# A change to a kernel

A Trainium2 kernel in raw Bass. Each change is traced through the code before it is run; then its result is given, and at the end why.

## The inputs

From the reference program:

~~~python
kernel_name = 'mk_decoder_postln_d1_seqx_r4_f8de18'
~~~

The reference program's inputs, by name, type and shape:

~~~text
x: float32 [8, 256, 256]
ctx_1024: float32 [8, 256, 256]
L0_attn_qkv_w: float32 [256, 768]
L0_attn_c1: float32 []
L0_attn_c2: float32 []
L0_attn_conv1_w: float32 [4, 1, 3]
L0_attn_gn_g: float32 [4]
L0_attn_gn_b: float32 [4]
L0_attn_conv2_w: float32 [1, 4, 3]
L0_attn_conv2_b: float32 [1]
L0_attn_ch_w1: float32 [256, 64]
L0_attn_ch_b1: float32 [64]
L0_attn_ch_w2: float32 [64, 256]
L0_attn_ch_b2: float32 [256]
L0_attn_proj_w: float32 [256, 256]
L0_attn_proj_b: float32 [256]
L0_xattn_Wq: float32 [256, 256]
L0_xattn_Wk: float32 [256, 256]
L0_xattn_Wv: float32 [256, 256]
L0_xattn_Wo: float32 [256, 256]
L0_xattn_W1: float32 [256, 256]
L0_xattn_b1: float32 [256]
L0_xattn_W2: float32 [256, 256]
L0_xattn_b2: float32 [256]
L0_xattn_ln1_g: float32 [256]
L0_xattn_ln1_b: float32 [256]
L0_xattn_ln2_g: float32 [256]
L0_xattn_ln2_b: float32 [256]
L0_ffn_in_proj_w: float32 [768, 256]
L0_ffn_in_proj_b: float32 [768]
L0_ffn_out_proj_w: float32 [256, 256]
L0_ffn_out_proj_b: float32 [256]
L0_ffn_ln1_g: float32 [256]
L0_ffn_ln1_b: float32 [256]
L0_ffn_ln2_g: float32 [256]
L0_ffn_ln2_b: float32 [256]
L0_ffn_w_group: float32 [256, 4]
L0_ffn_b_group: float32 [4]
L0_ffn_w_expert: float32 [4, 256, 2]
L0_ffn_b_expert: float32 [4, 2]
L0_ffn_w1: float32 [8, 256, 512]
L0_ffn_b1: float32 [8, 512]
L0_ffn_w2: float32 [8, 512, 256]
L0_ffn_b2: float32 [8, 256]
~~~

## The kernel

This version passes the check below. Parts that the changes do not touch are left out, as marked.

~~~python
from contextlib import ExitStack
import concourse.bass as bass
from concourse import mybir
F32 = mybir.dt.float32
F32R = mybir.dt.float32r
I32 = mybir.dt.int32
ALU = mybir.AluOpType
ACT = mybir.ActivationFunctionType
AX = mybir.AxisListType
P = 128
B, S, D = 8, 256, 256
T = S // P
C = D // P
NT = B * T
H, HD = 16, 16
HC = H // C
G, EPG = 4, 2
E = G * EPG
F = 512
FC = F // P
CH4 = 4
R = D // 4
EPS = 1e-5
PAIRS = B // 2
TILES = NT + E - 1
ROW = 2 * D
# ... lines 27 to 35 left out
def build(nc, I, out):
# ... lines 37 to 42 left out
    xc_d = scratch("xc_d", (B * S, ROW))
    outer = ExitStack()
    with outer:
        def sbo(name, shape, dt=F32):
            return outer.enter_context(nc.sbuf_tensor(name, shape, dt))
        ident = sbo("ident", [P, P])
        logit = sbo("logit", [P, NT, 12])
        stat = sbo("stat", [P, NT, 5])
        wtok = sbo("wtok", [P, T, B])
        xsum = sbo("xsum", [P, C, B])
        chan = sbo("chan", [P, C, B])
        nhalf = sbo("nhalf", [P, NT])
        bank = [outer.enter_context(nc.psum_tensor(f"bank{i}", [P, 512], F32)) for i in range(4)]
        pW = [outer.enter_context(nc.psum_tensor(f"wide{i}", [P, 1024], F32)) for i in range(2)]
        for wide in pW:
# ... lines 58 to 70 stand in the diff
        def sem(name):
            own.append(nc.alloc_semaphore(name=name))
            return own[-1]
        def next_stage():
            nc.clear_and_free_semaphores(list(own))
            own.clear()
# ... lines 77 to 87 stand in the diff
def plain(pe, out, left, right, start=True, stop=True):
    n = len(left)
    last = None
    for c in range(n):
        last = pe.matmul(out, left[c], right[c], start=(start and c == 0), stop=(stop and c == n - 1))
    return last
def product(pe, out, left, right, start=True, stop=True):
    n = len(left)
    last = None
    for c in range(n):
        (lh, ll), (rh, rl) = left[c], right[c]
        pe.matmul(out, lh, rh, start=(start and c == 0), stop=False)
        pe.matmul(out, lh, rl, start=False, stop=False)
        last = pe.matmul(out, ll, rh, start=False, stop=(stop and c == n - 1))
    return last
class Chain:
    def __init__(self, eng, semaphore, per=0, i=0, base=0):
        self.eng, self.sem, self.per, self.i, self.base, self.n = eng, semaphore, per, i, base, 0
    def __call__(self, ins):
        self.n += 1
        ins.then_inc(self.sem, 1)
        self.eng.wait_ge(self.sem, self.i * self.per + self.base + self.n)
def gate_stage(nc, I, sem, ident, nhalf, stat, xsum, chan, wtok, dw, ahead, pT, pD, pS, vT_d):
    with ExitStack() as ctx:
        def sb(name, shape, dt=F32):
            return ctx.enter_context(nc.sbuf_tensor("g_" + name, shape, dt))
# ... lines 114 to 126 left out
        gw = {n: sb(n, s) for n, s in dict(c1w=[32, 3], c2w=[32, 3], gg=[32, 1], gb=[32, 1], cb=[8, 1],
                                           w1=[P, C, R], b1=[R, 1], w2=[R, D], b2=[P, C]).items()}
        pairm = sb("pairm", [32, 32])
        selb = sb("selb", [32, B])
        selq = sb("selq", [32, B])
        t16 = [sb(f"t{i}", [P, NT]) for i in range(5)]
        arep = sb("arep", [P, T, B, CH4])
        apad = sb("apad", [32, S + 2])
        hpad = sb("hpad", [32, S + 2])
        y32 = [sb(f"y{i}", [32, S]) for i in range(6)]
        bn32, mv32 = sb("bn32", [32, 6]), sb("mv32", [32, 2])
        s32 = [sb(f"s32_{i}", [32, 1]) for i in range(8)]
        a8 = [sb(f"a8_{i}", [B, S]) for i in range(7)]
        c8 = [sb(f"c8_{i}", [B, 1]) for i in range(3)]
        hid = sb("hid", [R, B])
        hid0 = sb("hid0", [R, B])
        ze = [sb(f"ze{i}", [P, C, B]) for i in range(3)]
# ... lines 144 to 150 stand in the diff
        qk_mm, qk_st, v_mm, v_sb, v_out = lane("qk_mm"), lane("qk_st"), lane("v_mm"), lane("v_sb"), lane("v_out")
        chd, chd2 = sems("chain_stats chain_gates")
        arep_ok, a_tr, st_ok, gm_mm, dev_ok, gv_mm, var_ok, rstd_ok, y_ok, y_mm = sems(
            "arep_ok a_tr st_ok gm_mm dev_ok gv_mm var_ok rstd_ok y_ok y_mm")
        sg_in, sg_ex, sm_in, sm_ex, wt_ok, wt_tr, hid_mm, hid_ok, ch_mm, ch_in, ch_ex = sems(
            "sg_in sg_ex sm_in sm_ex wt_ok wt_tr hid_mm hid_ok ch_mm ch_in ch_ex")
        pX = pS[2:4]
        STAT_STEPS = 8
        block = ctx.enter_context(nc.Block())
        @block.sync
        def _(sp):
            sp.dma_start(w[:, :, :], I["qkv"].rearrange("(c p) n -> p c n", p=P)).then_inc(w_in, 16)
            with sp.Fori(0, PAIRS) as i:
                for l in range(2):
                    sp.wait_ge(x_tr[l], i + 1)
                    sp.dma_start(x[l][:, :, :], I["x"][bass.ds(2 * i + l, 1), :, :].rearrange(
                        "b (t p) d -> p (b t) d", p=P)).then_inc(x_in[l], 16)
            sp.dma_start(c12[:, :], I["c12"].partition_broadcast(P)).then_inc(small_in, 16)
            for n in ("c1w", "c2w", "gg", "gb", "cb", "b1", "w2", "b2"):
                sp.dma_start(gw[n][:, :], I["g_" + n]).then_inc(small_in, 16)
            sp.dma_start(gw["w1"][:, :, :], I["g_w1"].rearrange("(c p) n -> p c n", p=P)).then_inc(small_in, 16)
            for n in ORDER:
                if n not in (W_O, W_OB):
                    sp.dma_start(dw[:, n, :, :], I["wall"][n].rearrange("(c p) n -> p c n", p=P)).then_inc(dw_in, 16)
                    continue
                for c in range(C):
                    for g in range(2):
                        p0 = 64 * g + 32 * c
                        sp.dma_start(dw[p0:p0 + 32, n, :, :],
                                     I["wall"][n].rearrange("(c k g p) n -> c g p k n", c=C, k=C, g=2)[c, g]
                                     ).then_inc(dw_in, 16)
            for l in range(2):
                sp.dma_start(ahead["cin"][l][:, :, :], I["ctx"][l].rearrange("(t p) d -> p t d", p=P)).then_inc(ahead_in, 16)
                sp.dma_start(ahead["x"][l][:, :, :], I["x"][l].rearrange("(t p) d -> p t d", p=P)).then_inc(ahead_in, 16)
            sp.dma_start(ahead["pos"][:, :, :], I["pe"].rearrange("(t p) d -> p t d", p=P)).then_inc(ahead_in, 16)
# ... lines 186 to 196 stand in the diff
        def _(pool):
            pool.memset(nhalf[:, :], -0.5).then_inc(mask0, 1)
            pool.memset(ident[:, :], 0.0).then_inc(mask0, 1)
            pool.memset(pairm[:, :], 0.5).then_inc(mask0, 1)
            pool.memset(selb[:, :], 1.0).then_inc(mask0, 1)
            pool.memset(selq[:, :], 0.25).then_inc(mask0, 1)
            pool.wait_ge(mask0, 5)
            pool.affine_select(out=ident[:, :], in_=ident[:, :], compare_op=ALU.not_equal, fill=1.0, base=0,
                               pattern=[[-1, P]], channel_multiplier=1).then_inc(masks, 1)
            pm = pairm[:, :].rearrange("p (g c) -> p g c", c=2)
            pool.affine_select(out=pm, in_=pm, compare_op=ALU.is_ge, fill=0.0, base=0,
                               pattern=[[-2, 16], [0, 2]], channel_multiplier=1).then_inc(masks, 1)
            for m in (selb, selq):
# ... lines 210 to 218 left out
            pool.tensor_tensor(s32[3][:, :], s32[2][:, :], nhalf[0:32, 0:1], ALU.pow).then_inc(rstd_ok, 1)
        @block.tensor
        def _(pe):
# ... lines 222 to 227 left out
            def turn(i, l):
                pe.wait_ge(x_in[l], 16 * (i + 1))
                pe.wait_ge(x_lo[l], i + 1)
                for c in range(C):
                    for t in range(T):
                        last = pe.transpose(pX[l][:, c * S + t * P:c * S + (t + 1) * P],
                                            x[l][:, t, c * P:(c + 1) * P], ident[:, :])
                last.then_inc(x_tr[l], 1)
            def products(i, l):
# ... lines 237 to 239 left out
                for t in range(T):
                    last = product(pe, (pD[l], pT[l])[t][:, :],
# ... lines 242 to 263 left out
            for c in range(C):
                last = pe.matmul(pS[2][0:R, 0:B], gw["w1"][:, c, :], xsum[:, c, :], start=(c == 0), stop=(c == C - 1))
# ... lines 266 to 272 left out
            for t in range(T):
                last = pe.transpose(pT[0][0:32, t * P:(t + 1) * P],
                                    arep[:, t, :, :].rearrange("p b c -> p (b c)"), ident[:, :])
# ... lines 276 to 281 left out
            pe.matmul(pT[1][0:B, 0:S], selb[:, :], y32[5][:, :], start=True, stop=False)
            pe.matmul(pT[1][0:B, 0:S], selq[:, :], apad[:, 1:S + 1], start=False, stop=True).then_inc(y_mm, 1)
            pe.wait_ge(wt_ok, 1)
            for t in range(T):
                last = pe.transpose(pS[1][:, t * B:(t + 1) * B], a8[6][:, t * P:(t + 1) * P], ident[0:B, 0:B])
            last.then_inc(wt_tr, 1)
        @block.scalar
        def _(act):
# ... lines 290 to 292 left out
            act.wait_ge(w_in, 16)
# ... lines 294 to 322 left out
        def _(dve):
# ... lines 324 to 326 left out
            dve.wait_ge(w_in, 16)
# ... lines 328 to 335 left out
            def statistics(i, l, chain):
                qk = (pD[l], pT[l])
# ... lines 338 to 393 left out
            step(dve.tensor_scalar(hid0[:, :], pS[2][0:R, 0:B], 1.0 / S, gw["b1"][:, 0:1], MM, AD))
            dve.tensor_scalar(hid[:, :], hid0[:, :], 0.0, None, ALU.max).then_inc(hid_ok, 1)
            dve.wait_ge(a_tr, 1)
            step(dve.tensor_copy(apad[:, 1:S + 1], pT[0][0:32, 0:S]))
            w1, w2 = gw["c1w"], gw["c2w"]
            step(dve.tensor_scalar(y32[0][:, :], apad[:, 0:S], w1[:, 0:1], None, MM))
            step(dve.scalar_tensor_tensor(y32[1][:, :], apad[:, 1:S + 1], w1[:, 1:2], y32[0][:, :], MM, AD))
            step(dve.scalar_tensor_tensor(y32[2][:, :], apad[:, 2:S + 2], w1[:, 2:3], y32[1][:, :], MM, AD))
# ... lines 402 to 422 left out
            for c in range(C):
                last = dve.tensor_scalar(ze[0][:, c, :], pS[3][:, c * B:(c + 1) * B], gw["b2"][:, c:c + 1], None, AD)
            last.then_inc(ch_in, 1)
            dve.wait_ge(ch_ex, 1)
            step(dve.tensor_scalar(halves(ze[2]), halves(ze[1]), 1.0, None, AD))
            step(dve.reciprocal(halves(chan), halves(ze[2])))
            dve.wait_ge(y_mm, 1)
            dve.tensor_scalar(a8[0][:, :], pT[1][0:B, 0:S], gw["cb"][:, 0:1], None, AD).then_inc(sg_in, 1)
            dve.wait_ge(sg_ex, 1)
            step(dve.tensor_scalar(a8[2][:, :], a8[1][:, :], 1.0, None, AD))
            step(dve.reciprocal(a8[3][:, :], a8[2][:, :]))
            dve.tensor_reduce(c8[0][:, :], a8[3][:, :], AX.X, ALU.max, negate=True).then_inc(sm_in, 1)
            dve.wait_ge(sm_ex, 1)
            step(dve.reciprocal(c8[2][:, :], c8[1][:, :]))
# ... lines 437 to 442 stand in the diff
HALVES = 2
HB = HC // HALVES
FIRST, MIDDLE, LAST, TAIL = 16, 27, 10, 4
ROUNDS = (H // 4) * T
SWAP = ROUNDS
END = 2 * ROUNDS
AT_PE = {
    "own": {0: 5.75, 1: 9.25, 2: 12.1, 3: 13.35, 4: 16.2},
    "tail": {0: 0, 2: 0},
    "middle": {0: 0, 2: 0, 3: 0, 6: 1, 8: 3, 9: 4.25, 11: 6.25, 12: 7, 16: 14.95, 18: 16.95, 19: 16.95, 21: 16.95, 22: 16.95, 24: 16.95, 25: 16.95},
    "last": {0: 0, 2: 0.25, 3: 1.25, 6: 7.75, 8: 15},
    "first": {0: 2.5, 2: 3.75, 3: 4.25, 4: 5.5, 5: 6.5, 6: 8, 7: 10.75, 10: 15, 12: 16.45, 13: 16.7},
}
# ... lines 456 to 476 left out
AT_SP = {
    "own": {0: 0.5, 1: 12.75},
    "tail": {},
    "middle": {4: 0, 20: 15.2, 23: 16.7, 26: 16.95},
    "last": {5: 8},
    "first": {5: 8.45, 14: 15.2},
}
class Events:
    def __init__(self, semaphore, n, unit=1):
        self.s, self.n, self.unit = semaphore, n, unit
    def at(self, i, k):
        return (i * self.n + (k + 1)) * self.unit + 1
def opened(eng, *lanes):
# ... lines 490 to 505 stand in the diff
        Ex = both("E", [P, T, 4, S])
        va = both("va", [P, T, H, 2 * HD])
        cu = sb("cu", [P, QUADS, S])
        nmax = both("nmax", [P, T, H])
        mrow = sb("mrow", [HC, HALVES, 2, S], F32R)
        rsum = both("rsum", [P, T, H])
        x1, x2, x4, q, ao = (both(n, [P, T, D]) for n in "x1 x2 x4 q ao".split())
        th, thv, tx, vT = (both(n, [P, C, S]) for n in "th thv tx vT".split())
        bn, mv = both("bn", [P, T, 6]), both("mv", [P, T, 2])
        var, rstd = both("var", [P, T]), both("rstd", [P, T])
        tick = sb("tick", [P, 1])
        def one(name):
            return sem("a_" + name)
        def lane(name, n, unit=1):
            return [Events(sem(f"a_{name}{l}"), n, unit) for l in range(2)]
        def lanes(names, n):
            return [lane(name, n) for name in names.split()]
        ones_ok, w1_in, bias_ok = (one(n) for n in "ones_ok w1_in bias_ok".split())
# ... lines 524 to 541 left out
        block = ctx.enter_context(nc.Block())
# ... lines 543 to 580 left out
        def _(sp):
            opened(sp, cin_in, x_in, vT_in, x4_w, x5_w, *q_r, *k_r, *max_r)
            def load_cin(i, l):
                sp.dma_start(cin[l][:, :, :], I["ctx"][2 * i + l:2 * i + l + 1, :, :].rearrange(
                    "b (t p) d -> p (b t) d", p=P)).then_inc(cin_in[l].s, 16)
            def load_x(i, l):
                sp.dma_start(x[l][:, :, :], I["x"][2 * i + l:2 * i + l + 1, :, :].rearrange(
# ... lines 588 to 630 left out
            def middle(i, l, n):
# ... lines 632 to 640 left out
                elif n == 23:
                    stack_q(i, l, 1)
                elif n == 26:
                    sp.wait_ge(x4f_ok[l].s, x4f_ok[l].at(i, 0))
                    sp.dma_start(xc_d[(2 * i + l) * S:(2 * i + l + 1) * S, D:ROW].rearrange("(t p) d -> p t d", p=P),
                                 x1[l][:, :, :]).then_inc(x4_w[l].s, 16)
            def last(i, l, n):
                if n == 5:
                    sp.wait_ge(ln1[l].s, ln1[l].at(i, 1))
                    sp.dma_start(xc_d[(2 * i + l) * S:(2 * i + l + 1) * S, 0:D].rearrange("(t p) d -> p t d", p=P),
                                 x2[l][:, :, :]).then_inc(x5_w[l].s, 16)
            for l in range(2):
                sp.sem_inc(cin_in[l].s, 16)
# ... lines 654 to 661 stand in the diff
        @block.gpsimd
        def _(pool):
            opened(pool, cin_ok, xb_ok, rs_ok, q_ok, x1b_ok, x2b_ok, x4b_ok, x4f_ok)
            ones = Chain(pool, ones_ok)
            def set_ones(l):
                for r0 in (32, 96):
                    ones(pool.memset(K[l][r0:r0 + 32, :, :].bitcast(F32), 1.0))
                ones(pool.memset(va[l][:, :, :, :], 1.0))
            def row(r):
                return rows[:, r, :].unsqueeze(1).to_broadcast([P, T, D])
            def full(t):
                return t[:, :, :]
            def power(i, l, k):
                pool.wait_ge(var_ok[l].s, var_ok[l].at(i, k))
                pool.tensor_tensor(rstd[l][:, :], var[l][:, :], nhalf[:, 0:T], ALU.pow).then_inc(rs_ok[l].s, 1)
# ... lines 677 to 683 left out
            def first(i, l, n):
                if n == 0:
                    pool.wait_ge(cin_in[l].s, cin_in[l].at(i, 0))
                    pool.tensor_tensor(full(cin[l]), full(cin[l]), full(pos), AD).then_inc(cin_ok[l].s, 1)
# ... lines 688 to 694 left out
                elif n == 9:
                    pool.wait_ge(ln_x1[l].s, ln_x1[l].at(i, 0))
                    pool.wait_ge(mm_o[l].s, mm_o[l].at(i, -1))
                    pool.tensor_tensor(full(q[l]), full(x1[l]), full(pos), AD).then_inc(q_ok[l].s, 1)
# ... lines 699 to 719 left out
        def _(pe):
# ... lines 721 to 723 left out
            def turn(l, src, done):
                for c in range(C):
                    for t in range(T):
                        last = pe.transpose(pT[l][:, c * S + t * P:c * S + (t + 1) * P],
                                            src[l][:, t, c * P:(c + 1) * P], ident[:, :])
                last.then_inc(done[l].s, 1)
            def residual(l, bank):
                pe.matmul(bank[:, :], ident[:, :], halves(q[l]), start=True, stop=False)
            def by_token(l, src, w, bank, t, start=True):
                return plain(pe, bank[:, t * D:(t + 1) * D], [src[l][:, c, tok(t)] for c in range(C)],
                             [dw[:, w, c, :] for c in range(C)], start, start or t == T - 1)
            def bias(n, bank):
                pe.matmul(bank[:, :], bsplit[:, n, :], chunk_r[:, :], start=True, stop=False)
            def by_feature(l, w, bank, m, start=True):
                return plain(pe, bank[:, m * S:(m + 1) * S], [dw[:, w, c, tok(m)] for c in range(C)],
                             [th[l][:, c, :] for c in range(C)], start, start or m == C - 1)
            def values(i, l, a, g):
                pe.wait_ge(ex.s, ex.at(i, number(l, a) + 2 * g + 1))
                bank = (pT, pD)[g % 2][l]
# ... lines 743 to 753 left out
                    pe.wait_ge(va_b[l].s, va_b[l].at(i, 0))
                for kt in range(T):
                    for h in range(4):
                        last = pe.matmul(bank[32 * h:32 * h + 32, 0:S], va[l][:, kt, HC * (h // 2) + 2 * g + h % 2, :],
                                         Ex[g % 2][:, kt, h, :], start=(kt == 0), stop=(kt == T - 1))
                last.then_inc(av.s, 1)
            def scores(r, left, right, rows, l, done):
                jj, t = divmod(r, T)
                for e in range(2):
                    for c in range(C):
                        part_ = slice(64 * c, 64 * c + rows)
                        s = 2 * jj + e
                        last = pe.matmul(pW[r % 2][:, c * 512 + e * S:c * 512 + (e + 1) * S], left[l][part_, s, tok(t)],
                                         right[l][part_, s, :], start=True, stop=True)
# ... lines 768 to 774 stand in the diff
                    pe.wait_ge(q_r[c][l].s, q_r[c][l].at(i, a))
                for r in range(ROUNDS):
                    n = number(l, a) + r
                    if r < 2:
                        pe.wait_ge(ex.s, ex.at(i, max(n - 2, -1)))
                    else:
                        pe.wait_ge(mx.s, mx.at(i, n - 2))
                    scores(r, Q, K, QK_ROWS, l, s1)
                    beside(1 + r)
                for r in range(ROUNDS):
                    n = number(l, a) + r
                    if r % (ROUNDS // HALVES) == 0:
                        h = r // (ROUNDS // HALVES)
                        pe.wait_ge(max_r[h][l].s, max_r[h][l].at(i, a))
# ... lines 789 to 799 left out
            def turn_maxima(i, l, a, h):
# ... lines 801 to 807 left out
                for t in range(T):
                    last = pe.transpose(pT[l][0:HC, h * S + t * P:h * S + (t + 1) * P],
                                        nmax[l][:, t, h * HC:(h + 1) * HC], ident[:, :])
                last.then_inc(mx_tr[l].s, 1)
            def tail(i, l, a, n):
                if n == 0:
                    values(i, l, a, QUADS - 1)
                elif n == 2:
                    pe.wait_ge(cu_ok[l].s, cu_ok[l].at(i, (a + 1) * QUADS - 1))
                    for t in range(T):
                        bank = (pT, pD)[t][l]
                        for g in range(QUADS):
                            last = pe.transpose(bank[:, g * P:(g + 1) * P], cu[:, g, tok(t)], ident[:, :])
                    last.then_inc(cx_tr[l].s, 1)
            def first(i, l, n):
                if n == 0:
                    pe.wait_ge(cin_ok[l].s, cin_ok[l].at(i, 0))
                    pe.wait_ge(hi_ao[l].s, hi_ao[l].at(i, -1))
                    turn(l, cin, tr_cin)
# ... lines 827 to 832 left out
                elif n == 4:
                    by_token(l, th, W_V, pT[l], 0)
                elif n == 5:
                    by_token(l, th, W_V, pT[l], 1).then_inc(mm_v[l].s, 1)
# ... lines 837 to 854 left out
            def middle(i, l, n):
# ... lines 856 to 874 left out
                elif n == 11:
                    pe.wait_ge(x2b_ok[l].s, x2b_ok[l].at(i, 0))
                    residual(l, pT[l])
                    pe.wait_ge(hi_r[l].s, hi_r[l].at(i, 0))
                    by_token(l, th, W_2, pT[l], 0, False)
                elif n == 12:
                    by_token(l, th, W_2, pT[l], 1, False).then_inc(mm_w2[l].s, 1)
# ... lines 882 to 890 left out
                elif n == 21:
                    bias(1, pT[l])
                    by_feature(l, W_QB, pT[l], 0, False)
                elif n == 22:
                    by_feature(l, W_QB, pT[l], 1, False).then_inc(mm_q[l].s, 1)
# ... lines 896 to 900 left out
            def last(i, l, n):
# ... lines 902 to 916 left out
                elif n == 8:
# ... lines 918 to 920 left out
                    for t in range(T):
                        last_ = plain(pe, pD[l][:, t * 12:(t + 1) * 12], [tx[l][:, c, tok(t)] for c in range(C)],
                                      [wr[:, c, :] for c in range(C)])
# ... lines 924 to 926 left out
        def _(act):
            opened(act, hi_cin, hi_v, v_sb, hi_q, hi_x2, hi_r, hi_x4, hi_x5, hi_ao, k_hi, q_hi, mx_hi)
            act.sem_inc(ex.s, 1)
            def turned(l, dst, done):
                act.activation(halves(dst[l]), pT[l][:, :], ACT.Copy).then_inc(done[l].s, 1)
# ... lines 932 to 937 left out
            def attention(i, l, a, beside):
                for p in range(1 + SWAP):
                    beside(p)
                for r in range(ROUNDS):
# ... lines 942 to 946 left out
                    act.activation(Ex[g % 2][:, kt, :, :], pW[r % 2][:, :].rearrange("p (h s) -> p h s", h=4),
                                   ACT.Exp, scale=HD ** -0.5).then_inc(ex.s, 1)
                    beside(1 + SWAP + r)
            def own(i, l, a, h):
# ... lines 951 to 955 left out
                act.activation(mrow[:, h, 0, :], pT[l][0:HC, h * S:(h + 1) * S], ACT.Copy).then_inc(mx_hi[l].s, 1)
            def tail(i, l, a, n):
                pass
            def first(i, l, n):
                if n == 1:
# ... lines 961 to 965 left out
                    for c in range(C):
                        last_ = act.activation(thv[l][:, c, :], vT[l][:, c, :], ACT.Copy,
                                               scale=chan[:, c, 2 * i + l:2 * i + l + 1])
# ... lines 969 to 973 left out
                elif n == 5:
                    act.wait_ge(mm_v[l].s, mm_v[l].at(i, 0))
                    act.activation(va[l][:, :, :, 0:HD],
                                   pT[l][:, :].rearrange("p (t h d) -> p t h d", t=T, h=H), ACT.Copy
# ... lines 978 to 984 left out
            def middle(i, l, n):
# ... lines 986 to 1002 left out
                elif n == 23:
                    heads_hi(i, l, 0, pT, mm_q, q_r, 1, q_hi)
            def last(i, l, n):
                if n == 1:
                    act.wait_ge(tr_ao[l].s, tr_ao[l].at(i, 1))
                    act.wait_ge(mm_v[l].s, mm_v[l].at(i, 1))
                    turned(l, th, hi_ao)
                elif n == 7:
                    act.wait_ge(tr_x2[l].s, tr_x2[l].at(i, 1))
                    act.wait_ge(mm_r[l].s, mm_r[l].at(i, -1))
                    turned(l, tx, hi_x5)
            walk(act, AT_ACT, attention, own, tail, first, middle, last)
        @block.vector
        def _(dve):
            opened(dve, p_rd, ln_x1, cen_w, ln2, ln3, va_b, lg_ok, cen_o, ln1, k_lo0, k_lo, q_lo0, q_lo, cx_ok, var_ok,
                   mx_lo, cu_ok)
            dve.sem_inc(mx.s, 1)
# ... lines 1020 to 1026 stand in the diff
            dve.scalar_tensor_tensor(flat_s, flat_s.bitcast(F32), part[:, 0:1], flat_b, MM, AD).then_inc(bias_ok, 1)
            chain = Chain(dve, dch)
            def heads_lo(i, l, x_, bank, hi, a, lo0, lo):
                dve.wait_ge(hi[l].s, hi[l].at(i, a))
                for c in range(C):
                    last = dve.tensor_tensor(stage[l][:, x_, c, 1, :], bank[l][:, c * S:(c + 1) * S],
                                             stage[l][:, x_, c, 0, :].bitcast(F32), SU)
                    last.then_inc((lo0, lo)[c][l].s, 1)
            def moments(i, l, y):
                for t in range(T):
                    last = dve.bn_stats(bn[l][:, t, :], y(t))
                chain(last)
                dve.memset(tick[:, :], 0.0)
                for t in range(T):
# ... lines 1041 to 1046 left out
            def normed(i, l, bank, gain, done, k):
                moments(i, l, lambda t: bank[l][:, t * D:(t + 1) * D])
                for t in range(T):
                    last = dve.scalar_tensor_tensor(x2[l][:, t, :], bank[l][:, t * D:(t + 1) * D], mv[l][:, t, 0:1],
                                                    rows[:, gain, :], SU, MM)
                last.then_inc(done[l].s, 1)
                dve.wait_ge(done[l].s, done[l].at(i, k))
            def scaled(i, l, k, y, done, bias=None, out=None):
                dve.wait_ge(rs_ok[l].s, rs_ok[l].at(i, k))
                for t in range(T):
# ... lines 1057 to 1059 left out
                    elif bias is not None:
                        last = dve.scalar_tensor_tensor(y[l][:, t, :], y[l][:, t, :], rstd[l][:, t:t + 1],
                                                        rows[:, bias, :], MM, AD)
# ... lines 1063 to 1066 left out
            def attention(i, l, a, beside):
                beside(0)
                for r in range(ROUNDS):
                    jj, t = divmod(r, T)
                    dve.wait_ge(s1.s, s1.at(i, number(l, a) + r))
                    dve.tensor_reduce(nmax[l][:, t, :].rearrange("p (h c q e) -> p h q c e", h=HALVES, c=C, q=2)[
                                          :, jj // 2, jj % 2, :, :],
                                      pW[r % 2][:, :].rearrange("p (c e s) -> p c e s", c=C, e=2),
# ... lines 1075 to 1083 left out
            def maxima_lo(i, l, a, h):
                dve.wait_ge(mx_hi[l].s, mx_hi[l].at(i, 2 * a + h))
                dve.tensor_tensor(mrow[:, h, 1, :], pT[l][0:HC, h * S:(h + 1) * S],
                                  mrow[:, h, 0, :].bitcast(F32), SU).then_inc(mx_lo[l].s, 1)
            def context(i, l, a, g):
                dve.wait_ge(av.s, av.at(i, (a * 2 + l) * QUADS + g))
                dve.tensor_copy(cu[:, g, :], (pT, pD)[g % 2][l][:, 0:S]).then_inc(cu_ok[l].s, 1)
            def tail(i, l, a, n):
                if n == 1:
                    context(i, l, a, QUADS - 1)
                elif n == 3:
                    dve.wait_ge(cx_tr[l].s, cx_tr[l].at(i, a))
                    for t in range(T):
                        bank = (pT, pD)[t][l][:, :].rearrange("p (h e) -> p h e", h=H)
                        last = dve.reciprocal(rsum[l][:, t, :], bank[:, :, HD:HD + 1].rearrange("p h o -> p (h o)"))
                    chain(last)
                    for t in range(T):
                        bank = (pT, pD)[t][l][:, :].rearrange("p (h e) -> p h e", h=H)
# ... lines 1102 to 1105 left out
            def first(i, l, n):
                if n == 3:
                    heads_lo(i, l, 1, pD, k_hi, 0, k_lo0, k_lo)
                elif n == 8:
# ... lines 1110 to 1112 left out
                    for t in range(T):
                        last_ = dve.scalar_tensor_tensor(x1[l][:, t, :], pD[l][:, t * D:(t + 1) * D],
                                                         wtok[:, t, 2 * i + l:2 * i + l + 1], x[l][:, t, :], MM, AD)
# ... lines 1116 to 1122 left out
            def middle(i, l, n):
# ... lines 1124 to 1129 left out
                elif n == 13:
                    dve.wait_ge(mm_w2[l].s, mm_w2[l].at(i, 0))
                    normed(i, l, pT, R_XG2, cen_w, 0)
# ... lines 1133 to 1141 left out
                elif n == 23:
                    heads_lo(i, l, 0, pT, q_hi, 1, q_lo0, q_lo)
                elif n == 26:
                    dve.wait_ge(mm_v[l].s, mm_v[l].at(i, 1))
                    dve.tensor_tensor(va[l][:, :, :, 0:HD],
                                      pD[l][:, :].rearrange("p (t h d) -> p t h d", t=T, h=H),
                                      rows[:, R_BV, :].rearrange("p (h d) -> p h d", h=H).unsqueeze(1
                                          ).to_broadcast([P, T, H, HD]), AD).then_inc(va_b[l].s, 1)
            def last(i, l, n):
                if n == 4:
                    dve.wait_ge(mm_o[l].s, mm_o[l].at(i, 1))
                    normed(i, l, pD, R_FG1, cen_o, 1)
                elif n == 5:
                    scaled(i, l, 4, x2, ln1, bias=R_FB1)
                elif n == 9:
                    dve.wait_ge(mm_r[l].s, mm_r[l].at(i, 0))
                    dve.tensor_tensor(logit[:, (2 * i + l) * T:(2 * i + l + 1) * T, :],
                                      pD[l][:, 0:T * 12].rearrange("p (t n) -> p t n", t=T),
                                      brow[:, :].unsqueeze(1).to_broadcast([P, T, 12]), AD).then_inc(lg_ok[l].s, 1)
# ... lines 1161 to 1174 stand in the diff
        line = sb("line", [P, P])
        gate = sb("gate", [P, NT])
        gates = sb("gates", [P, TILES])
        free = sb("free", [P, TILES])
        gain = sb("gain", [P, D])
        cst = sb("cst", [P, NT + TILES])
        low, ones = sb("low", [P, P]), sb("ones", [P, P])
        gl, gx, gp, raw, ohg = (sb(n, [P, NT, G]) for n in "gl gx gp raw ohg".split())
        el, ee, ep, pick = (sb(n, [P, NT, G, EPG]) for n in "el ee ep pick".split())
        esel, ohe = sb("esel", [P, NT, EPG]), sb("ohe", [P, NT, EPG])
        r16 = some(6, "r", [P, NT])
        em, es = sb("em", [P, NT, G]), sb("es", [P, NT, G])
        oh = sb("oh", [P, NT, E])
        cum = some(2, "cum", [P, NT, E])
        rank = sb("rank", [P, NT, E])
        cmp_n = sb("cmp_n", [P, E, NT])
        ntile = some(4, "ntile", [P, E])
        start = sb("start", [P, E])
        cmp_t = sb("cmp_t", [P, TILES, E])
        texp = sb("texp", [P, TILES])
        texp_i = sb("texp_i", [P, TILES], I32)
        after, token = sb("after", [P, 1]), sb("token", [P, NT])
        ids, oids = sb("ids", [P, TILES], I32), sb("oids", [P, TILES], I32)
        xs = some(XB, "xs", [P, ROW])
        xT, hb, hT = some(2, "xT", [P, C, P]), some(2, "hb", [P, F]), some(2, "hT", [P, FC, P])
# ... lines 1200 to 1205 left out
        def one(name):
            return sem("m_" + name)
        w_in, b_in, c_in, m0, masks, cst_in = (one(n) for n in "w_in b_in c_in m0 masks cst_in".split())
        g_in, g_ex, e_in, e_ex, oh_ok, cnt_mm, line_mm, want_ok, place_ok, id_mm, id_ok, oid_ok, tab_ok, rch = (
            one(n) for n in "g_in g_ex e_in e_ex oh_ok cnt_mm line_mm want_ok place_ok id_mm id_ok oid_ok tab_ok rch".split())
        xs_in = [one(f"xs_in{b}") for b in range(XB)]
        out_w = [one(f"out_w{l}") for l in range(2)]
        x_tr, h_mm, h_tr, y_mm, xT_ok, hb_ok, hT_ok, o_ok, rs1_ok, rs2_ok = (
            one(n) for n in "x_tr h_mm h_tr y_mm xT_ok hb_ok hT_ok o_ok rs1_ok rs2_ok".split())
        y_ok, z_ok, s1_ok, a1_ok, c_ok, var1_ok, u_ok, s2_ok, a2_ok, var2_ok, mr_ok = (
            one(n) for n in "y_ok z_ok s1_ok a1_ok c_ok var1_ok u_ok s2_ok a2_ok var2_ok mr_ok".split())
        pX, pH, pHT, pY = bank[0:2], bank[2:4], bank[4:6], bank[6:8]
        def there(c):
            return 0 <= c < TILES
        def done(eng, semaphore, c):
            if c >= 0:
                eng.wait_ge(semaphore, c + 1)
        def expert(eng, c):
            return eng.value_load(texp_i[0:1, c:c + 1], min_val=0, max_val=E - 1)
        block = ctx.enter_context(nc.Block())
        @block.sync
        def _(sp):
# ... lines 1228 to 1234 stand in the diff
        def _(pool):
            pool.memset(low[:, :], 1.0).then_inc(m0, 1)
            pool.memset(ones[:, :], 1.0).then_inc(m0, 1)
            pool.wait_ge(m0, 2)
            pool.affine_select(out=low[:, :], in_=low[:, :], compare_op=ALU.is_ge, fill=0.0, base=-1,
                               pattern=[[1, P]], channel_multiplier=-1).then_inc(masks, 1)
            def gather(c):
                done(pool, u_ok, c - XB)
                pool.indirect_dma_start(out=xs[c % XB][:, :], out_offset=None, in_=xc_d,
                                        in_offset=bass.IndirectOffsetOnAxis(ap=ids[:, c:c + 1], axis=0)
                                        ).then_inc(xs_in[c % XB], 16)
            pool.wait_ge(id_ok, 1)
            for c in range(AHEAD):
                gather(c)
            flat_out = out.rearrange("b s d -> (b s) d")
            for c in range(TILES + 4):
                if there(c + AHEAD):
                    gather(c + AHEAD)
                if there(c):
                    done(pool, var1_ok, c)
                    pool.tensor_tensor(rstd1[c % 2][:, :], var1[c % 2][:, :], nhalf[:, 0:1], ALU.pow).then_inc(rs1_ok, 1)
                if there(c - 1):
                    done(pool, var2_ok, c - 1)
                    done(pool, o_ok, c - 1 - UB)
                    pool.tensor_tensor(rstd2[(c - 1) % UB][:, :], var2[(c - 1) % UB][:, :], nhalf[:, 0:1], ALU.pow
# ... lines 1260 to 1269 left out
        def _(pe):
            pe.wait_ge(m0, 2)
            pe.wait_ge(masks, 1)
            pe.matmul(bank[5][:, 0:P], ones[:, :], low[:, :], start=True, stop=True).then_inc(line_mm, 1)
            pe.wait_ge(oh_ok, 1)
            flat = oh[:, :, :].rearrange("p n e -> p (n e)")
            pe.matmul(bank[6][:, 0:NT * E], low[:, :], flat, start=True, stop=True)
            pe.matmul(bank[7][:, 0:NT * E], ones[:, :], flat, start=True, stop=True).then_inc(cnt_mm, 1)
            pe.wait_ge(want_ok, 3)
            for n in range(NT):
                if n % 4 == 0:
                    pe.wait_ge(place_ok, n // 4 + 1)
                last = pe.matmul(bank[0][:, 0:3 * TILES], place[:, n, :], want[:, n, :, :].rearrange("p k c -> p (k c)"),
                                 start=(n == 0), stop=(n == NT - 1))
# ... lines 1284 to 1290 stand in the diff
                    pe.wait_ge(xs_in[(c + 2) % XB], 16 * ((c + 2) // XB + 1))
                    done(pe, xT_ok, c)
                    for k in range(C):
                        last = pe.transpose(pX[l][:, k * P:(k + 1) * P], xs[(c + 2) % XB][:, k * P:(k + 1) * P], ident[:, :])
                    last.then_inc(x_tr, 1)
                if there(c + 1):
                    l = (c + 1) % 2
                    e = expert(pe, c + 1)
                    done(pe, hb_ok, c - 1)
                    done(pe, xT_ok, c + 1)
                    plain(pe, pH[l][:, :], [xT[l][:, k, :] for k in range(C)],
                          [w1[:, bass.ds(e, 1), k, :].rearrange("p o f -> p (o f)") for k in range(C)]
                          ).then_inc(h_mm, 1)
                if there(c - 1):
                    l = (c - 1) % 2
# ... lines 1306 to 1311 stand in the diff
                if there(c):
                    l = c % 2
                    done(pe, hb_ok, c)
                    done(pe, hT_ok, c - 2)
                    for k in range(FC):
                        last = pe.transpose(pHT[l][:, k * P:(k + 1) * P], hb[l][:, k * P:(k + 1) * P], ident[:, :])
                    last.then_inc(h_tr, 1)
        @block.scalar
        def _(act):
            act.dma_start(gain[:, :], I["rows"][R_FG2].partition_broadcast(P)).then_inc(c_in, 16)
            act.wait_ge(g_in, 1)
            act.activation(gx[:, :, :], gl[:, :, :], ACT.Exp).then_inc(g_ex, 1)
            act.wait_ge(e_in, 1)
            act.activation(ee[:, :, :, :], el[:, :, :, :], ACT.Exp).then_inc(e_ex, 1)
# ... lines 1326 to 1344 left out
        def _(dve):
# ... lines 1346 to 1348 left out
            lg = logit[:, :, 0:G]
            le = logit[:, :, G:G + E].rearrange("p n (g e) -> p n g e", g=G)
# ... lines 1351 to 1392 left out
            step(dve.tensor_copy(flat(cum[0]), bank[7][:, 0:NT * E]))
# ... lines 1394 to 1400 left out
            step(dve.tensor_tensor(flat(rank), bank[6][:, 0:NT * E], flat(total), AD))
            step(dve.tensor_tensor(flat(rank), bank[7][:, 0:NT * E], flat(rank), SU))
            dve.wait_ge(cst_in, 16)
            step(dve.tensor_tensor(cmp_n[:, :, :], total[:, NT - 1, :].unsqueeze(2).to_broadcast([P, E, NT]),
                                   cst[:, 0:NT].unsqueeze(1).to_broadcast([P, E, NT]), ALU.is_gt))
# ... lines 1406 to 1408 left out
            while shift < E:
                a, b_ = ntile[src], ntile[3 - src]
                step(dve.tensor_copy(b_[:, 0:shift], a[:, 0:shift]))
                step(dve.tensor_tensor(b_[:, shift:], a[:, shift:], a[:, 0:E - shift], AD))
# ... lines 1413 to 1416 left out
            step(dve.tensor_tensor(rank[:, :, :], start[:, :].unsqueeze(1).to_broadcast([P, NT, E]), rank[:, :, :], SU))
# ... lines 1418 to 1428 left out
                dve.tensor_tensor(want[:, :, k, :], want[:, :, 2, :], what[:, :].unsqueeze(2).to_broadcast([P, NT, TILES]), MM
                                  ).then_inc(want_ok, 1)
            for n in range(0, NT, 4):
                dve.tensor_tensor(place[:, n:n + 4, :], line[:, :].unsqueeze(1).to_broadcast([P, 4, P]),
                                  r16[4][:, n:n + 4].unsqueeze(2).to_broadcast([P, 4, P]), ALU.is_equal).then_inc(place_ok, 1)
            step(dve.tensor_tensor(cmp_t[:, :, :], cst[:, NT:].unsqueeze(2).to_broadcast([P, TILES, E]),
                                   ends[:, :].unsqueeze(1).to_broadcast([P, TILES, E]), ALU.is_ge))
            step(dve.tensor_reduce(texp[:, :], cmp_t[:, :, :], AX.X, AD))
            step(dve.tensor_scalar(texp[:, :], texp[:, :], float(E - 1), None, ALU.min))
            dve.tensor_copy(texp_i[:, :], texp[:, :]).then_inc(tab_ok, 1)
            dve.wait_ge(tab_ok, 1)
            dve.wait_ge(id_mm, 1)
            dve.tensor_copy(ids[:, :], bank[0][:, 0:TILES]).then_inc(id_ok, 1)
# ... lines 1442 to 1448 stand in the diff
                done(dve, h_mm, c)
                done(dve, h_tr, c - 2)
                dve.tensor_tensor(hb[c % 2][:, :], pH[c % 2][:, :], b1[:, bass.ds(e, 1), :].rearrange("p o f -> p (o f)"), AD
                                  ).then_inc(hb_ok, 1)
            def first_a(c):
                e = expert(dve, c)
                done(dve, y_mm, c)
                done(dve, z_ok, c - 2)
                dve.tensor_tensor(y[c % 2][:, :], pY[c % 2][:, 0:D], b2[:, bass.ds(e, 1), :].rearrange("p o f -> p (o f)"), AD
                                  ).then_inc(y_ok, 1)
            def first_b(c):
                done(dve, y_ok, c)
                done(dve, c_ok, c - 2)
# ... lines 1462 to 1513 left out
def layouts(inputs):
    import numpy as np
    g = {k: np.asarray(v) for k, v in inputs.items()}
    a = {"x": g["x"], "ctx": g["ctx_1024"]}
# ... lines 1518 to 1536 left out
    a["wr"] = np.concatenate([f_("w_group"), f_("w_expert").transpose(1, 0, 2).reshape(D, E)], 1)
    a["br"] = np.concatenate([f_("b_group"), f_("b_expert").reshape(E)])
    a["bfeat"] = np.stack([x_("b1"), by_head(bi[0:D]), by_head(bi[D:2 * D])], 1).reshape(C, P, 3).transpose(0, 2, 1)
    a["bfeat"] = np.concatenate([a["bfeat"]] * 2)
    a["chunk"] = np.tile(np.repeat(np.eye(C, dtype=np.float32), S, axis=1), (2, 1))
    a["part"] = np.repeat(np.eye(2, dtype=np.float32), C, axis=0)
    a["rows"] = np.stack([g["L0_attn_proj_b"], x_("b2"), bi[2 * D:], f_("out_proj_b"), x_("ln1_g"), x_("ln1_b"),
                          x_("ln2_g"), x_("ln2_b"), f_("ln1_g"), f_("ln1_b"), f_("ln2_b"), f_("ln2_g")])
    a["w1"], a["b1"], a["w2"], a["b2"] = f_("w1"), f_("b1"), f_("w2"), f_("b2")
    a["cst"] = np.concatenate([P * np.arange(NT), np.arange(TILES)]).astype(np.float32)
    pos = np.arange(S, dtype=np.float32)[:, None]
    div = np.exp(np.arange(0, D, 2, dtype=np.float32) * np.float32(-np.log(10000.0) / D))
    pe = np.zeros((S, D), np.float32)
    pe[:, 0::2] = np.sin(pos * div)
    pe[:, 1::2] = np.cos(pos * div)
    a["pe"] = pe
    return {k: np.ascontiguousarray(v) for k, v in a.items()}
def kernel(**inputs):
# ... lines 1555 to 1557 left out
    arrays, I = {}, {}
    for name, a in layouts(inputs).items():
        arrays[f"in_{name}_dram"] = a
        I[name] = nc.dram_tensor(f"in_{name}_dram", a.shape, mybir.dt.from_np(a.dtype), kind="ExternalInput").ap()
    out = nc.dram_tensor("out_dram", (B, S, D), F32, kind="ExternalOutput").ap()
    build(nc, I, out)
    r = _run(nc, [arrays], core_ids=[0])
    return r.results[0]["out_dram"]
~~~

## The check

Each version is built for the chip and then run in the instruction-level simulator with its race detector on. The run must end, and the outputs must be finite and agree with the reference within bounds. A version can fail by a data race, a semaphore race, a deadlock, NaN or inf, wrong values, a read of memory that it has not written, or a refusal by the build. The simulator fills memory that was never written with NaN and refuses most reads of bytes that still belong to an earlier tile. The race detector takes semaphore waits and drains, with what follows from them, as order. Queue order serves between TensorE's matmuls and transposes, except in the row-tile case below; on another engine it does not order a compute instruction's write after an earlier compute instruction's read, whatever the distance. It also counts as data races, when nothing orders them, two engines on one PSUM bank and 32-partition quadrant, reads included; two matmuls from different row tiles of one tiling mode into one bank and quadrant; and two Pool instructions in which different Q7 cores both read or both write the same 16 partitions, the cores being counted from each operand's start partition. A wait on an engine's compute instruction covers its earlier compute instructions. Most reads of SBUF or PSUM bytes last written under another tensor's name are refused, padding included.

## Change 1, to the kernel above

~~~diff
--- before.py
+++ after.py
@@ -58,13 +58,14 @@
             bank += [wide[:, 0:512], wide[:, 512:1024]]
         pT, pD, pS = bank[0:2], bank[2:4], bank[4:8]
         w1 = sbo("w1", [P, E, C, F])
+        b2 = sbo("b2", [P, E, D])
         dense = outer.enter_context(ExitStack())
         def sbd(name, shape, dt=F32):
             return dense.enter_context(nc.sbuf_tensor(name, shape, dt))
         dw = sbd("dw", [P, WEIGHTS, C, D])
         ahead = {"cin": [sbd(f"cin{l}", [P, T, D]) for l in range(2)], "x": [sbd(f"x{l}", [P, T, D]) for l in range(2)],
                  "pos": sbd("pos", [P, T, D]), "rows": sbd("rows", [P, 11, D]), "brow": sbd("brow", [P, 12]),
-                 "bfeat": sbd("bfeat", [2 * C, 3, P]), "chunk": sbd("chunk", [2 * C, C * S]),
+                 "bfeat": sbd("bfeat", [2 * C, 3, P]), "chunk_r": sbd("chunk_r", [2 * C, C * S], F32R),
                  "part": sbd("part", [2 * C, 2]),
                  "wr": sbd("wr", [P, C, 12])}
         own = []
@@ -77,11 +78,11 @@
             nc.all_engine_barrier()
         gate_stage(nc, I, sem, ident, nhalf, stat, xsum, chan, wtok, dw, ahead, pT, pD, pS, vT_d)
         next_stage()
-        attention_stage(nc, I, sem, ident, nhalf, chan, wtok, logit, dw, w1, ahead, pT, pD, pW,
+        attention_stage(nc, I, sem, ident, nhalf, chan, wtok, logit, dw, w1, b2, ahead, pT, pD, pW,
                         vT_d, xc_d)
         next_stage()
         dense.close()
-        moe_stage(nc, I, sem, ident, nhalf, logit, w1, bank, xc_d, out)
+        moe_stage(nc, I, sem, ident, nhalf, logit, w1, b2, bank, xc_d, out)
         next_stage()
 def halves(t):
     return t[:, :, :].rearrange("p a b -> p (a b)")
@@ -144,7 +145,8 @@
         def sems(names):
             return (sem("g_" + n) for n in names.split())
         w_in, small_in, w_hi, w_lo, mask0, masks = sems("w_in small_in w_hi w_lo mask0 masks")
-        dw_in, ahead_in = sems("dw_in ahead_in")
+        dw_in, ahead_in, chunk_in = sems("dw_in ahead_in chunk_in")
+        chunk = ctx.enter_context(nc.sbuf_tensor("g_chunk", [2 * C, C * S], F32))
         lane = lambda n: [sem(f"g_{n}{l}") for l in range(2)]
         x_in, x_tr, x_hi, x_lo = lane("x_in"), lane("x_tr"), lane("x_hi"), lane("x_lo")
         x_sum = sem("g_x_sum")
@@ -186,11 +188,11 @@
             sp.dma_start(ahead["rows"][:, :, :], I["rows"][0:11].rearrange("r d -> (r d)").partition_broadcast(P)
                          ).then_inc(ahead_in, 16)
             sp.dma_start(ahead["bfeat"][:, :, :], I["bfeat"]).then_inc(ahead_in, 16)
-            sp.dma_start(ahead["chunk"][:, :], I["chunk"]).then_inc(ahead_in, 16)
+            sp.dma_start(chunk[:, :], I["chunk"]).then_inc(chunk_in, 16)
             sp.dma_start(ahead["part"][:, :], I["part"]).then_inc(ahead_in, 16)
             sp.dma_start(ahead["brow"][:, :], I["br"].partition_broadcast(P)).then_inc(ahead_in, 16)
             sp.dma_start(ahead["wr"][:, :, :], I["wr"].rearrange("(c p) n -> p c n", p=P)).then_inc(ahead_in, 16)
-            sp.wait_ge(ahead_in, 16 * 11)
+            sp.wait_ge(ahead_in, 16 * 10)
             sp.wait_ge(dw_in, 16 * DW_LOADS)
         SMALL = 16 * 10
         @block.gpsimd
@@ -437,6 +439,8 @@
             dve.tensor_scalar(a8[6][:, :], a8[4][:, :], c8[2][:, 0:1], None, MM).then_inc(wt_ok, 1)
             dve.wait_ge(wt_tr, 1)
             step(dve.tensor_copy(wtok[:, :, :].rearrange("p t b -> p (t b)"), pS[1][:, 0:T * B]))
+            dve.wait_ge(chunk_in, 16)
+            dve.tensor_copy(ahead["chunk_r"][:, :], chunk[:, :])
 R_PROJ, R_B2, R_BV, R_BO, R_XG1, R_XB1, R_XG2, R_XB2, R_FG1, R_FB1, R_FB2, R_FG2 = range(12)
 QK_ROWS = 3 * HD
 QKM_ROWS = QK_ROWS + 2
@@ -490,16 +494,15 @@
     for lane in lanes:
         for e in lane:
             eng.sem_inc(e.s, 1)
-def attention_stage(nc, I, sem, ident, nhalf, chan, wtok, logit, dw, w1, ahead, pT, pD, pW,
+def attention_stage(nc, I, sem, ident, nhalf, chan, wtok, logit, dw, w1, b2, ahead, pT, pD, pW,
                     vT_d, xc_d):
     with ExitStack() as ctx:
         def sb(name, shape, dt=F32):
             return ctx.enter_context(nc.sbuf_tensor("a_" + name, shape, dt))
         def both(name, shape, dt=F32):
             return [sb(f"{name}{l}", shape, dt) for l in range(2)]
-        cin, x, pos, rows, brow, bfeat, chunk, part, wr = (
-            ahead[n] for n in "cin x pos rows brow bfeat chunk part wr".split())
-        chunk_r = sb("chunk_r", [2 * C, C * S], F32R)
+        cin, x, pos, rows, brow, bfeat, chunk_r, part, wr = (
+            ahead[n] for n in "cin x pos rows brow bfeat chunk_r part wr".split())
         bsplit = sb("bsplit", [2 * C, 3, P], F32R)
         Q, K = both("Q", [P, HC, S], F32R), both("K", [P, HC, S], F32R)
         stage = both("stage", [P, 2, C, 2, S], F32R)
@@ -654,8 +657,9 @@
                 sp.sem_inc(x_in[l].s, 16)
                 load_v(0, l)
             sp.dma_start(w1[:, :, :, :], I["w1"].rearrange("e (c p) f -> p e c f", p=P)).then_inc(w1_in, 16)
+            sp.dma_start(b2[:, :, :], I["b2"].partition_broadcast(P)).then_inc(w1_in, 16)
             walk(sp, AT_SP, attention, own, tail, first, middle, last)
-            sp.wait_ge(w1_in, 16)
+            sp.wait_ge(w1_in, 32)
             for l in range(2):
                 sp.wait_ge(x4_w[l].s, x4_w[l].at(PAIRS, -1))
                 sp.wait_ge(x5_w[l].s, x5_w[l].at(PAIRS, -1))
@@ -768,7 +772,7 @@
                 last.then_inc(done.s, 1)
             def attention(i, l, a, beside):
                 if i == 0 and a == 0 and l == 0:
-                    pe.wait_ge(bias_ok, 5)
+                    pe.wait_ge(bias_ok, 4)
                 beside(0)
                 for c in range(C):
                     pe.wait_ge(k_r[c][l].s, k_r[c][l].at(i, a))
@@ -1020,7 +1024,6 @@
             step = Chain(dve, bias_ok)
             flat_b = bfeat[:, :, :].rearrange("p n f -> p (n f)")
             flat_s = bsplit[:, :, :].rearrange("p n f -> p (n f)")
-            step(dve.tensor_copy(chunk_r[:, :], chunk[:, :]))
             step(dve.tensor_copy(flat_s, flat_b))
             step(dve.tensor_tensor(flat_b, flat_b, flat_s.bitcast(F32), SU))
             step(dve.tensor_scalar(flat_b, flat_b, part[:, 1:2], None, MM))
@@ -1161,14 +1164,14 @@
             walk(dve, AT_DVE, attention, own, tail, first, middle, last)
 XB, UB = 6, 4
 AHEAD = 4
-def moe_stage(nc, I, sem, ident, nhalf, logit, w1, bank, xc_d, out):
+def moe_stage(nc, I, sem, ident, nhalf, logit, w1, b2, bank, xc_d, out):
     with ExitStack() as ctx:
         def sb(name, shape, dt=F32):
             return ctx.enter_context(nc.sbuf_tensor("m_" + name, shape, dt))
         def some(n, name, shape, dt=F32):
             return [sb(f"{name}{l}", shape, dt) for l in range(n)]
         w2 = sb("w2", [P, E, FC, D])
-        b1, b2 = sb("b1", [P, E, F]), sb("b2", [P, E, D])
+        b1 = sb("b1", [P, E, F])
         past = sb("past", [P, NT, TILES + 1])
         want = sb("want", [P, NT, 3, TILES])
         place = sb("place", [P, NT, P])
@@ -1228,7 +1231,6 @@
             sp.dma_start(cst[:, :], I["cst"].partition_broadcast(P)).then_inc(cst_in, 16)
             sp.dma_start(b1[:, :, :], I["b1"].partition_broadcast(P)).then_inc(b_in, 16)
             sp.dma_start(w2[:, :, :, :], I["w2"].rearrange("e (c p) f -> p e c f", p=P)).then_inc(w_in, 16)
-            sp.dma_start(b2[:, :, :], I["b2"].partition_broadcast(P)).then_inc(b_in, 16)
             for l in range(2):
                 sp.wait_ge(out_w[l], 16 * ((TILES + 1 - l) // 2))
         @block.gpsimd
@@ -1284,7 +1286,6 @@
             last.then_inc(id_mm, 1)
             pe.wait_ge(tab_ok, 1)
             pe.wait_ge(oid_ok, 1)
-            pe.wait_ge(w_in, 16)
             for c in range(-2, TILES + 1):
                 if there(c + 2):
                     l = c % 2
@@ -1306,6 +1307,8 @@
                     e = expert(pe, c - 1)
                     done(pe, y_ok, c - 3)
                     done(pe, hT_ok, c - 1)
+                    if c == 1:
+                        pe.wait_ge(w_in, 16)
                     plain(pe, pY[l][:, 0:D], [hT[l][:, k, :] for k in range(FC)],
                           [w2[:, bass.ds(e, 1), k, :].rearrange("p o f -> p (o f)") for k in range(FC)]
                           ).then_inc(y_mm, 1)
@@ -1442,7 +1445,7 @@
             step(dve.tensor_scalar(free[:, :], bank[0][:, 2 * TILES:3 * TILES], -float(B * S), float(B * S), MM, AD))
             step(dve.tensor_copy(gates[:, :], bank[0][:, TILES:2 * TILES]))
             dve.tensor_tensor(oids[:, :], free[:, :], bank[0][:, 0:TILES], AD).then_inc(oid_ok, 1)
-            dve.wait_ge(b_in, 32)
+            dve.wait_ge(b_in, 16)
             dve.wait_ge(c_in, 16)
             def inner(c):
                 e = expert(dve, c)
~~~

### Trace

1. The hunks in order.
 - Outer: `b2 = sbo("b2", [P, E, D])` is added. The dense tensor `chunk` (F32) becomes `chunk_r` (F32R).
 - `build`: `b2` is passed to the attention and moe stages.
 - Gate: new semaphore `chunk_in` and new buffer `g_chunk`. The chunk load moves to that buffer, and the `ahead_in` wait goes from 176 to 160. DVE ends with a wait and a copy into `chunk_r`.
 - Attention: `a_chunk_r` goes. SP loads `b2` on `w1_in`, and the final wait becomes 32. The PE wait on `bias_ok` goes from 5 to 4, and one DVE step is removed.
 - Moe: `m_b2` and its load go, `b_in` goes from 32 to 16, and the PE wait on `w_in` moves inside the loop to `c == 1`.

2. `ahead_in` count. The loads that increment it are: cin twice, x twice, pos, rows, bfeat, part, brow, wr. That is 4+1+1+1+3 = 10, or 160, and `sp.wait_ge(ahead_in, 16 * 10)` asks for exactly all of them. Every one is confirmed before SP leaves the block. The count agrees.

3. `chunk_in`. There is one DMA and one increment of 16. Its only printed waiter is `dve.wait_ge(chunk_in, 16)`. The skill page on DMA says only the full 16 means the data has landed, and the wait is for the full 16. SP reaches this load without needing the late DVE work: its printed earlier waits are on `x_tr`, which PE raises in its turns. No cycle appears, and no second DMA shares the semaphore.

4. Operands of the new copy. `chunk` is [4, 512] F32 in SBUF, written by the DMA under the name `g_chunk`. `chunk_r` is [4, 512] F32R in SBUF. Shape and types are those of the removed `tensor_copy(chunk_r, chunk)`. The rounding write for the F32R matmul operand is still made by an engine and not by a DMA. PE later reads it under the same name, `chunk_r`, in dense memory that stays open until `dense.close()`.

5. The copy carries no increment. Is the PE read of `chunk_r` in `bias(n, bank)` ordered after it?
 - In attention, DVE issues the four `bias_ok` instructions later on the same engine: copy, subtract, multiply by `part[:, 1:2]`, and the final `scalar_tensor_tensor`.
 - `step` is `Chain(dve, bias_ok)`, with waits for 1, 2 and 3. The last instruction raises the count to 4.
 - PE waits `bias_ok` 4, and a wait on an engine's compute instruction covers its earlier compute instructions. The unmarked copy is covered.
 The old count was 5 with the chunk step, so 4 is the new total, and no fifth increment is awaited in a printed line.

6. Is the source `g_chunk` safe when its bytes are reused by attention tensors that Pool or SP writes early? DVE's last gate instruction has no semaphore, so the stage boundary has to finish it. The boundary is the end of `nc.Block()`, then `clear_and_free_semaphores`, then `nc.all_engine_barrier()`. The passing code leans on the same boundary: the last `logit` write increments only `lg_ok`, no printed line waits for it in the final trip, and the moe stage then reads `logit` and reuses the memory of attention. The clear of `chunk_in` is ordered with its DVE wait by the same block end.

7. `w1_in`. Two DMAs from SP, `w1` and `b2`, share it. The partial-count warning in the Trainium skill's page on DMA (two DMAs in flight on one semaphore) bites when a wait is for less than the sum. The printed wait is `sp.wait_ge(w1_in, 32)`, the whole sum, so both have landed. The stage boundary follows, and moe's `first_a` on DVE reads `b2[:, bass.ds(e, 1), :]` after it. Writer and reader use the one name `b2`. `I["b2"]` is [8, 256], broadcast to [128, 8, 256], as in the removed line.

8. Space in attention, bytes per partition.
 - Outer: 512+768+320+4·64 = 1856, w1 32768, b2 8192, together 42816.
 - Dense without `dw`: cin 4096, x 4096, pos 2048, rows 11264, brow 48, bfeat 1536, chunk_r 2048, part 8, wr 96, together 25240.
 - Attention: bsplit 1536, Q and K 32768, stage 16384, Ex 16384, va 8192, cu 4096 (QUADS 4), nmax 256, mrow 4096, rsum 256, the five token pairs 20480, the four feature pairs 16384, small ones 164, together 120996.
 The sum is 189052 plus 2048 per weight. WEIGHTS is in a left-out line. The roles suggest eleven: one projection, four for each attention, and two feed-forward. That gives 22528 and a total of 211580.

9. The limit. The skill page on SBUF gives 224 KiB less 16 KiB, or about 208 KiB. The margin is about 1,200. If small tensors are padded to 32 bytes, about 230 more are used and about 1,000 remain. Twelve weights would need 213628 and fail. Ten leave more room. With eleven, keeping both `chunk` and `a_chunk_r` would have overflowed, so removing 2048 is exactly what makes room. This is tight but fits on the printed names.

10. Space elsewhere. Gate gains 8192+2048, on a base of 42816+47768 = 90584 of outer and dense memory. Its printed own buffers are small, such as `[32, 256]` and `[8, 256]` rows. Its left-out ones cannot be totalled. Moe has lost `m_b2` and holds the outer `b2`, so its sum is unchanged.

11. Moe `b_in`. The one remaining printed increment is the `b1` load, 16, and DVE waits 16. Both `inner` (b1) and `first_a` (b2) follow that wait. `c_in` is untouched.

12. Moe `w_in`. `w2` is read by PE only in the `pY` matmuls under `there(c - 1)`.
 - c=-2, -1, 0: c-1 is -3, -2, -1, so no read occurs.
 - c=1: index 0, and the wait for 16 stands right before `plain`.
 - c=2 to TILES: later on the same engine, already satisfied.
 The first two loop trips use x transposes and `w1` matmuls, and `w1` landed in attention. The load of `w2` is issued by SP without waiting on PE in the printed lines, so no cycle forms.

13. Weighing. No count disagrees and each moved reader has its writer ordered. The residual risk is the unseen WEIGHTS constant against the space limit. The riskiest new access is the unmarked DVE copy into `chunk_r`, and `pe.wait_ge(bias_ok, 4)` closes it, with the stage barrier closing its source. The forecast is a pass.

Verdict before the run: it passes the check (chance of passing: 88 in 100).

### Result

The version passed the check. It also gave the right result on a Trainium2 chip.

## Why change 1 passed

A near version deadlocked:

~~~text
DeadlockException: Deadlock detected!
simulate(): machine quiescent with 18 timeline(s) still parked — deadlock:
  core 0 I-1356: parked on SemWait { wait: SyncWait { sync_type: semaphore, id: 224, ant_name: Some("a_var_ok1"), wait_mode: sem_ge_imm, wait_value: Some(2), wait_reg: None }, receive_overhead_ns: 35 }
  core 0 I-1606: parked on SemWait { wait: SyncWait { sync_type: semaphore, id: 102, ant_name: Some("a_bias_ok"), wait_mode: sem_ge_imm, wait_value: Some(5), wait_reg: None }, receive_overhead_ns: 12 }
[cut]
~~~

From that version to this one:

~~~diff
--- before.py
+++ after.py
@@ -773,5 +773,5 @@
             def attention(i, l, a, beside):
                 if i == 0 and a == 0 and l == 0:
-                    pe.wait_ge(bias_ok, 5)
+                    pe.wait_ge(bias_ok, 4)
                 beside(0)
                 for c in range(C):
~~~

The easiest place to break was the count on `bias_ok`. The change deletes `step(dve.tensor_copy(chunk_r[:, :], chunk[:, :]))`, one of four `Chain` steps. Three steps remain, plus the `scalar_tensor_tensor` with `.then_inc(bias_ok, 1)`, so the semaphore ends at 4, not 5. `pe.wait_ge(bias_ok, 4)` asks for exactly that.

The near version differs only in keeping `pe.wait_ge(bias_ok, 5)`. Its message shows I-1606 parked on `a_bias_ok` with value 5, a value nothing supplies. I-1356, parked on `a_var_ok1` at 2, matches Pool's first `var_ok[l].at(i, k)` (i = 0, k = 0) and is likely downstream of the stopped TensorE. The message cuts the other timelines. The rule, a wait above the total of its increments never passes, follows from the code and is shown by the message.

Lowering the count does not expose `chunk_r`. DVE now writes it at the gate stage's end, after `dve.wait_ge(chunk_in, 16)`. The four later DVE instructions follow it, and by the check's rule a wait on an engine's compute instruction covers its earlier compute instructions. The block end and `nc.all_engine_barrier()` also lie between. The chip run of this version was right; the near version on a chip is not run.

The trace in hindsight. Step 5 decided it: waits for 1, 2 and 3, then a last increment to 4, matched to PE's wait of 4. The near version's parked wait for 5 confirms that count. Step 10 has one slip: its base of 90584 already holds the 8192 of `b2`, so only the 2048 of `g_chunk` comes on top. 

Step 8 guessed eleven weights from "The roles suggest eleven", and steps 9 and 10 use that guess. The recount holds for eleven: 189052 + 22528 = 211580, which is about 1,200 under about 212,800. The pass settles that the kernel fits, but not the weight count. Step 6 leaned on the boundary with left-out lines between; the pass in the simulator shows no race there, and the chip result was right.

To carry over. When a step is moved out of a chain that counts on a semaphore, recount every remaining increment against the constant in the other engine's wait. Then check that the moved write, if it has no increment of its own, is still covered before its reader.
